# Banded multi-head attention encoder layer followed by a top-two mixture of experts

A Trainium2 kernel in raw Bass, and a series of changes to it. Each change is traced through the code, then its result is given.

`attention_block` walks 32 sequences in groups of four as a software pipeline over all five engines, with one program per engine and explicit semaphores for every dependency between them. It writes the attention output, scatters the normalised rows into `rows` by chosen expert, and leaves a tile plan in `row_of` and `expert_of`. `expert_block` then handles 71 tiles of 128 rows: `sp` loads a tile into a ring of four `x` buffers, ScalarE's `split` and VectorE's `low` write its high and low parts into one of two `x_cat` buffers, and TensorE transposes them and multiplies by the expert's weights. ScalarE applies the gelu, VectorE adds the bias and weighs the row, and GpSimd adds the result into `out` by token number. Counts on semaphores such as `x_hi`, `x_lo`, `xT_mm`, `y_done` and `added` order each reuse of a buffer.

## The inputs

The reference program's inputs, by name, type and shape:

~~~text
x: int32 [32, 128]
mask_BS_i1_0: int32 [32, 128]
fside_BSS_graph: float32 [32, 128, 128]
L0_tok_tok_emb: float32 [30522, 192]
L0_tok_seg_emb: float32 [2, 192]
L0_tok_pos_emb: float32 [128, 192]
L0_tok_dense_w: float32 [192, 192]
L0_tok_dense_b: float32 [192]
L0_tok_ln_gamma: float32 [192]
L0_tok_ln_beta: float32 [192]
L0_attn_Wq: float32 [192, 768]
L0_attn_bq: float32 [768]
L0_attn_Wk: float32 [192, 768]
L0_attn_bk: float32 [768]
L0_attn_Wv: float32 [192, 768]
L0_attn_bv: float32 [768]
L0_attn_Wo: float32 [768, 192]
L0_attn_bo: float32 [192]
L0_ffn_Wr: float32 [8, 192]
L0_ffn_Wi: float32 [8, 768, 192]
L0_ffn_bi: float32 [8, 768]
L0_ffn_Wo: float32 [8, 192, 768]
L0_ffn_bo: float32 [8, 192]
~~~

## The kernel

This version passes the check below. Parts that the changes do not touch are left out, as marked.

~~~python
import concourse.bass as bass
from concourse import mybir
from contextlib import ExitStack
f32 = mybir.dt.float32
f32r = mybir.dt.float32r
bf16 = mybir.dt.bfloat16
i32 = mybir.dt.int32
u32 = mybir.dt.uint32
ALU = mybir.AluOpType
ACT = mybir.ActivationFunctionType
AX = mybir.AxisListType
P = 128
B, S, D = 32, 128, 192
DC = D // 2
NH, HD = 12, 64
A = NH * HD
HALF = 32
BAND = 2 * HALF + 1
G = 4
NG = B // G
SLOT = HALF + S
PITCH = NH * SLOT
HEAD_PAIRS = ((0, 4), (4, 6))
NE, F = 8, 768
FC = F // P
T = B * S
REGION = T + P
ROW = D + 2
NOWHERE = NE * REGION
TILES = (2 * T + NE * (P - 1)) // P
NO_TOKEN = 2 * T
STEPS = T // P
EARLY, CONSTANTS = 6, 24
KC = 5
TERMS = ((0, 0), (1, 1), (2, 2), (0, 3), (3, 4))
def wait_apart(eng, passed, sem, value):
    if not isinstance(value, int):
        value = eng.to_reg(value)
        eng.wait_ge(passed, 1)
    if not isinstance(value, int) or value > 0:
        eng.wait_ge(sem, value)
def exists(m):
    return not isinstance(m, int) or 0 <= m < B
def wait_count(eng, sem, value):
    if not isinstance(value, int) or value > 0:
        eng.wait_ge(sem, value)
def attention_block(nc, dram, shared):
# ... lines 48 to 51 left out
    with ctx:
        def sb(name, shape, dt=f32):
            return ctx.enter_context(nc.sbuf_tensor(name, shape, dt))
        def sem(name):
            return ctx.enter_context(nc.semaphore(name))
# ... lines 57 to 105 left out
        v = sb("v", [P, G, A])
        score = [sb(f"score{k}", [P, NH, S]) for k in range(2)]
        prob = [sb(f"prob{k}", [P, NH, S]) for k in range(4)]
        zeros = prob[3][:].rearrange("p (o h) s -> p o (h s)", o=2)[:, 0, :]
        bias_row = {m: s_[:].rearrange("p (o h) s -> p o (h s)", o=2)[:, o, :]
                    for m, s_, o in (("q", score[0], 0), ("k", score[0], 1), ("v", score[1], 0))}
        band_max = sb("band_max", [P, NH])
        band_max0 = [sb(f"band_max0_{k}", [P, NH]) for k in range(2)]
        e_zero = [sb(f"e_zero{k}", [P, NH]) for k in range(2)]
        band_sum = sb("band_sum", [P, NH])
        denom = sb("denom", [P, NH])
        r_denom = sb("r_denom", [P, NH])
        p_zero = sb("p_zero", [P, NH])
        probT = sb("probT", [P, NH, S])
        oT = sb("oT", [P, A // P, S])
        h2 = [sb(f"h2_{k}", [P, D]) for k in range(2)]
# ... lines 122 to 124 left out
        rstd2 = sb("rstd2", [P, 1])
        row_a = [sb(f"row_a{k}", [P, ROW]) for k in range(2)]
        row_b = [sb(f"row_b{k}", [P, ROW]) for k in range(2)]
        x2T = sb("x2T", [DC, 2, S])
        logits = sb("logits", [P, NE])
# ... lines 130 to 140 left out
        pick2 = sb("pick2", [P, NE])
        pos_f = sb("pos_f", [P, 2])
        pos = [sb(f"pos{k}", [P, 2], i32) for k in range(2)]
        expert_no = sb("expert_no", [P, NE])
        tile_no = sb("tile_no", [P, TILES])
        base = sb("base", [P, NE])
        count = sb("count", [P, NE])
        over = sb("over", [P, NE, STEPS])
        tiles = sb("tiles", [P, NE])
        upto = [sb(f"upto{k}", [P, NE]) for k in range(4)]
        jump = sb("jump", [P, NE])
        owner = sb("owner", [P, TILES])
        passed, jumps = (s_[:].rearrange("p h s -> p (h s)")[:, 0:TILES * NE].rearrange("p (t e) -> p t e", e=NE)
                         for s_ in score)
        offset = sb("offset", [P, TILES])
        row_f = sb("row_f", [P, TILES])
        ps_s = ctx.enter_context(nc.psum_tensor("ps_s", [P, 1024], f32))
        ps_probT = [ctx.enter_context(nc.psum_tensor(f"ps_probT{i}", [P, 512], f32)) for i in range(2)]
        ps_o = ctx.enter_context(nc.psum_tensor("ps_o", [P, 1024], f32))
        ps_a = ctx.enter_context(nc.psum_tensor("ps_a", [P, 512], f32))
        ps_x = ctx.enter_context(nc.psum_tensor("ps_x", [P, 512], f32))
        ps_score = ps_s[:].rearrange("p (o i s) -> p o i s", o=2, s=S)
        ps_qk = [ps_s[:, 0:512], ps_s[:, 512:1024]]
        ps_oT = ps_o[:, 0:A].rearrange("p (c s) -> p c s", s=S)
        ps_attn = ps_o[:, A:A + D]
        ps_logits = ps_x[:, 0:NE]
# ... lines 167 to 174 left out
        const_in = sem("const_in")
        ids_in = sem("ids_in")
        w_in = {m: sem(f"w{m}_in") for m in "qkv"}
        pad_zero = sem("pad_zero")
        setup_pool = sem("setup_pool")
        setup_dve = sem("setup_dve")
        later = sem("later")
        plan = sem("plan")
        zeros_out = sem("zeros_out")
        raw_in = sem("raw_in")
        raw_hi_done = sem("raw_hi_done")
        raw_lo_done = sem("raw_lo_done")
        split_out = sem("split_out")
        w_hi = sem("w_hi")
        w_lo = sem("w_lo")
        wv_lo = sem("wv_lo")
        graph_in = [sem(f"graph_in{k}") for k in range(G)]
        tok_in = [sem(f"tok_in{k}") for k in range(G)]
        staged = sem("staged")
        seg_done = sem("seg_done")
        emb_done = sem("emb_done")
        agg_mm = sem("agg_mm")
        agg_ev = sem("agg_ev")
        proj_mm = sem("proj_mm")
        h0_done = sem("h0_done")
# ... lines 200 to 205 left out
        x_done = sem("x_done")
        x_lo = sem("x_lo")
        xt_mm = sem("xt_mm")
        xt_ev = sem("xt_ev")
# ... lines 210 to 245 left out
        def bcast(row):
            return bass.AP(row.tensor, row.offset, [[0, P]] + list(row.ap))
        def all_heads(stat, w=BAND):
            return stat[:].unsqueeze(2).broadcast_to([P, NH, w])
        def low_part_of(m, raw, eng, done):
            i = "qkv".index(m)
            flat = raw[:].rearrange("p a b -> p (a b)")
            before_this = 3 if m == "k" else 0
            eng.wait_ge(w_hi, 3 * i + 3)
            eng.tensor_tensor(w_split[m][:, 3, :], flat[:, 0:A], w_split[m][:, 0, :].bitcast(f32),
# ... lines 256 to 262 left out
        def _(sp):
# ... lines 264 to 268 left out
            def load_graph(n, k):
                sp.dma_start(graph[k][:], graphT[n]).then_inc(graph_in[k], 16)
# ... lines 271 to 289 left out
            sp.wait_ge(setup_pool, CONSTANTS)
            sp.dma_start(shear[0:P * PITCH].rearrange("(n h m) -> n h m", h=NH, m=SLOT)[:, :, 0:HALF],
                         prob[0][:, :, 0:HALF]).then_inc(pad_zero, 16)
            sp.dma_start(shear[P * PITCH:P * PITCH + HALF].rearrange("(o m) -> o m", o=1),
                         prob[0][0:1, 0, 0:HALF]).then_inc(pad_zero, 16)
            sp.dma_start(dram["w_up"][:, 4, 64:P, :].rearrange("e p f -> p e f"),
                         zeros[0:64].unsqueeze(1).broadcast_to([64, NE, F])).then_inc(zeros_out, 16)
            sp.wait_ge(pad_zero, 32)
            def store_h2(m, k):
                wait_apart(sp, setup_pool, h2_done, 3 * m + 1)
                sp.dma_start(out[bass.ds(m * S, S), :], h2[k % 2][:]).then_inc(out_free[k % 2], 16)
            def shift(c, k):
                wait_apart(sp, setup_pool, score_ev, 2 * c + 2)
                sp.dma_start(shear[0:P * PITCH].rearrange("(n h m) -> n h m", h=NH, m=SLOT)[:, :, HALF:SLOT],
                             score[k % 2][:]).then_inc(shear_out, 16)
                wait_apart(sp, setup_pool, shear_out, 16 * c + 16)
                wait_apart(sp, setup_pool, probT_mm, 3 * c - 9)
                if isinstance(c, int) and c == 3:
                    sp.wait_ge(zeros_out, 16)
                sp.dma_start(prob[k][:, :, 0:BAND],
                             bass.AP(shear.tensor, 0, [[PITCH + 1, P], [SLOT, NH], [1, BAND]])).then_inc(band_in, 16)
            def load_raw(e, c):
                value = 176 * e + 64 * c
                if not isinstance(value, int) or value > 0:
                    wait_apart(sp, setup_pool, split_out, value)
                sp.dma_start(up_raw[0:DC], dram["wi"][bass.ds(e, 1), c * DC:(c + 1) * DC, :].rearrange("o p f -> (o p) f")
                             ).then_inc(raw_in, 16)
                if c:
                    sp.dma_start(up_raw[DC:DC + 1], dram["bi"][bass.ds(e, 1), :]).then_inc(raw_in, 16)
            def store_split(e, c):
                wait_apart(sp, setup_pool, raw_lo_done, 2 * e + c + 1)
                hi, lo = up_hi, up_raw
                if c == 0:
                    parts = ((hi, 0, 96, 0, 0), (hi, 0, 64, 1, 64), (hi, 64, 96, 2, 0), (lo, 0, 96, 3, 0))
                else:
                    parts = ((hi, 0, 32, 0, 96), (hi, 32, 96, 1, 0), (hi, 0, 96, 2, 32), (lo, 0, 32, 3, 96),
                             (lo, 32, 96, 4, 0), (hi, 96, 97, 4, 64), (lo, 96, 97, 4, 96))
                for src, r0, r1, chunk, at in parts:
                    sp.dma_start(dram["w_up"][bass.ds(e, 1), chunk, at:at + r1 - r0, :].rearrange("o p f -> (o p) f"),
                                 src[r0:r1].bitcast(f32)).then_inc(split_out, 16)
            def group(g):
                n = 4 * g
                if exists(n + 4):
                    for k in range(G):
                        wait_apart(sp, setup_pool, agg_mm, n + k + 1)
                        load_graph(n + 4 + k, k)
                for k in range(G):
                    c = n + k
                    if exists(c - 4):
                        store_h2(c - 4, k)
                    if exists(c - 1):
                        wait_apart(sp, setup_pool, band_in, 16 * c)
                    if exists(c - 2) and k % 2 == 0:
                        store_split(*((g, 0) if k else (g - 1, 1)))
                    if exists(c):
                        shift(c, k)
                    if exists(c) and k % 2 == 0:
                        load_raw(g, k // 2)
            group(0)
            group(1)
            with sp.Fori(2, NG - 1) as g:
                group(g)
            group(NG - 1)
            group(NG)
            group(NG + 1)
            sp.wait_ge(split_out, 176 * NE)
            for k in range(2):
                sp.wait_ge(out_free[k], 16 * (B // 2 + 1))
        @block.gpsimd
        def _(pool):
# ... lines 360 to 368 left out
            def gather(k):
                pool.indirect_dma_start(tok[k][:], None, dram["tok_emb"],
                                        bass.IndirectOffsetOnAxis(ap=ids4[:, k:k + 1], axis=0)).then_inc(tok_in[k], 16)
            for k in range(G):
# ... lines 373 to 389 left out
            def rstd(var_sem, value, mv, ve, out_, eps, done, n):
                wait_apart(pool, setup_pool, var_sem, value)
                pool.tensor_scalar(ve[:], mv[:, 1:2], eps, None, ALU.add).then_inc(done, 1)
                wait_apart(pool, setup_pool, done, 2 * n + 1)
                pool.tensor_tensor(out_[:], ve[:], minus_half[:], ALU.pow).then_inc(done, 1)
            def rstd0(a):
                rstd(h0_done, 3 * a + 3, h_mv, h_ve, h_rstd, 1e-12, h0_rstd, a)
            def affine(a, k):
                wait_apart(pool, setup_pool, hn_done, a + 1)
                pool.tensor_tensor(hg[:], hn[:], gamma[:], ALU.mult).then_inc(h1_done, 1)
                wait_apart(pool, setup_pool, h1_done, 2 * a + 1)
                pool.tensor_tensor(h1[k % 2][:], hg[:], beta[:], ALU.add).then_inc(h1_done, 1)
# ... lines 402 to 405 left out
            def rstd1_(a):
                rstd(h1_stat, 2 * a + 2, mv1, ve1, rstd1, 1e-5, h1_rstd, a)
            def low_part(a, k):
                wait_apart(pool, setup_pool, x_done, 3 * a + 3)
                flat = x_cat[k % 2][:].rearrange("p c s -> p (c s)")
                pool.tensor_tensor(flat[:, D:2 * D], x_full[:], flat[:, 0:D], ALU.subtract).then_inc(x_lo, 1)
            def stage_seg(g):
                wait_apart(pool, setup_pool, seg_done, 4 * g + 4)
# ... lines 414 to 426 left out
            def rstd2_(n):
                rstd(h2_done, 3 * n + 3, mv2, ve2, rstd2, 1e-5, h2_rstd, n)
            def scatter(n, k):
# ... lines 430 to 434 left out
                for row, free, c in ((row_a, rowa_free, 0), (row_b, rowb_free, 1)):
                    pool.indirect_dma_start(rows, bass.IndirectOffsetOnAxis(ap=pos[k % 2][:, c:c + 1], axis=0),
                                            row[k % 2][:], None).then_inc(free[k % 2], 16)
            pool.wait_ge(staged, 2)
            embed(0, 0)
# ... lines 440 to 450 left out
            made(pool.tensor_copy(token_no[:], token_i[:]))
            made(pool.tensor_scalar(route[:], expert_no[:], float(REGION), None, ALU.mult))
            made(pool.memset(ones_bf[:], 1.0))
            made(pool.memset(before[:], 1.0))
# ... lines 455 to 482 left out
            pool.tensor_copy(tile_no[:], tile_i[:]).then_inc(later, 1)
            pool.tensor_scalar(base[:], expert_no[:], float(REGION), None, ALU.mult).then_inc(later, 1)
            pool.tensor_copy(step[:], step_i[:]).then_inc(later, 1)
            pool.memset(filler[:, D + 1:D + 2], float(NO_TOKEN)).then_inc(later, 1)
            pool.wait_ge(later, 4)
            pool.tensor_scalar(tile_row[:], tile_no[:], float(P), None, ALU.mult).then_inc(later, 1)
            pool.wait_ge(emb_done, 2 * G)
            pool.tensor_copy(ids4[:], ids[:, G:2 * G]).then_inc(staged, 1)
# ... lines 491 to 493 left out
            def group(g):
                n = 4 * g
                a = n + 4
                more = exists(a)
                if more:
                    stage_seg(g)
                for k in range(G):
                    c = n + k
                    first = (0, 1, 3, 3)[k]
                    if exists(c - 1):
                        subtract_max(c - 1, (k + 3) % G)
                    if more and k == 0:
                        embed(a, 0)
                    if more and k:
                        low_part(a + (0, 0, 1, 3)[k], (0, 0, 1, 3)[k])
                    if more and k == 2:
                        affine(a + 2, 2)
                    if exists(c - 5):
                        scatter(c - 5, (k + 3) % G)
                    if more and k < 2:
                        embed(a + k + 1, k + 1)
                        rstd0(a + k)
                        affine(a + k, k)
                    if more and k == 2:
                        rstd1_(a + 2)
                        rstd0(a + 3)
                    if exists(c - 3):
                        rstd2_(c - 3)
                    if more and k == 0:
                        rstd1_(a)
                        keep(a, 0)
                    if more and k == 1:
                        rstd0(a + 2)
                        rstd1_(a + 1)
                        keep(a + 1, 1)
                        embed(a + 3, 3)
                    if more and k == 2:
                        affine(a + 3, 3)
                        keep(a + 2, 2)
                        low_part(a + 2, 2)
                        rstd1_(a + 3)
                        keep(a + 3, 3)
                    if more and k == 3:
                        stage_ids(g)
                        for j in range(G):
                            gather(j)
                    if exists(n) and k in (1, 3):
                        low_raw(g, k // 2)
# ... lines 542 to 614 left out
            def x2_t(n):
                act.wait_ge(x2T_mm, n + 1)
                act.activation(x2T[:], ps_x2T, ACT.Copy).then_inc(x2T_ev, 1)
# ... lines 618 to 639 left out
            def group(g):
                n = 4 * g
                a = n + 4
                more = exists(a)
                for k in range(G):
                    c = n + k
                    first = (0, 1, 3, 3)[k]
                    k1, k2, k3 = (k + 3) % G, (k + 2) % G, (k + 1) % G
                    if more and k == 0:
                        act.wait_ge(staged, 2 * g + 4)
                        segment(a, 0)
                    if more and k < 3:
                        segment(a + k + 1, k + 1)
                    if exists(c):
                        scores(c, k, (0,))
                    if exists(c - 3):
                        prob_t(c - 3, k3, 1)
                    if exists(c):
                        v_low(c, k)
                    if exists(n) and k in (1, 3):
                        high_raw(g, k // 2)
                    if exists(c - 4):
                        x2_t(c - 4)
                    if exists(c):
                        scores(c, k, (1,))
                    if more and k < 3:
                        agg(a + first)
                    if exists(c - 1):
                        exps(c - 1, k1)
                    if exists(c - 3):
                        prob_t(c - 3, k3, 2)
                        o_t(c - 3, 0)
                    if more and k == 3:
                        x_t(a + 2, 2)
                    if exists(c - 3):
                        o_t(c - 3, 1)
                    if more and k:
                        x_t(a + (0, 0, 1, 3)[k], (0, 0, 1, 3)[k])
                    if more and k == 1:
                        agg(a + 2)
                    if more and k == 3:
                        qk(g + 1, 0)
                    if exists(c - 2):
                        fill(c - 2, k2)
                    if exists(c - 4):
                        copy_row(c - 4, k)
                        exp_gap(c - 4)
                    if more and k == 3:
                        for t in range(1, 6):
                            qk(g + 1, t)
# ... lines 690 to 697 left out
        def _(dve):
# ... lines 699 to 706 left out
            def norm0(a):
                dve.wait_ge(h0_rstd, 2 * a + 2)
                dve.tensor_scalar(hn[:], h0[:], h_mv[:, 0:1], h_rstd[:, 0:1], ALU.subtract, ALU.mult).then_inc(hn_done, 1)
            def stat1(a, k):
                dve.wait_ge(h1_done, 2 * a + 2)
# ... lines 712 to 714 left out
            def x_parts(a, k):
# ... lines 716 to 719 left out
                dve.tensor_scalar(cat[:, 0:D].bitcast(f32r), h1[k % 2][:], mv1[:, 0:1], rstd1[:, 0:1],
                                  ALU.subtract, ALU.mult).then_inc(x_done, 1)
                dve.tensor_scalar(cat[:, 2 * D:2 * D + 64].bitcast(f32r), h1[k % 2][:, P:D], mv1[:, 0:1], rstd1[:, 0:1],
                                  ALU.subtract, ALU.mult).then_inc(x_done, 1)
                dve.tensor_scalar(x_full[:], h1[k % 2][:], mv1[:, 0:1], rstd1[:, 0:1],
                                  ALU.subtract, ALU.mult).then_inc(x_done, 1)
            def qk(g, t):
                dve.wait_ge(qk_mm[1], 6 * g + t + 1)
# ... lines 728 to 733 left out
            def maximum(n, k):
# ... lines 735 to 737 left out
                dve.wait_ge(max_done, 2 * n + 1)
                dve.tensor_scalar(band_max0[k % 2][:], band_max[:], 0.0, None, ALU.max).then_inc(max_done, 1)
            def normalise(n, k):
                dve.wait_ge(exp_done, 2 * n + 2)
# ... lines 742 to 744 left out
                dve.scalar_tensor_tensor(denom[:], e_zero[k % 2][:], float(S - BAND), band_sum[:],
                                         ALU.mult, ALU.add).then_inc(norm_done, 1)
                dve.wait_ge(norm_done, 5 * n + 2)
                dve.reciprocal(r_denom[:], denom[:]).then_inc(norm_done, 1)
                dve.wait_ge(norm_done, 5 * n + 3)
                wait_count(dve, fill_done, n)
                dve.tensor_tensor(p_zero[:], e_zero[k % 2][:], r_denom[:], ALU.mult).then_inc(norm_done, 1)
                dve.tensor_tensor(band, band, all_heads(r_denom), ALU.mult).then_inc(norm_done, 1)
            def prob_t(n, k):
                dve.wait_ge(probT_mm, 3 * n + 1)
                dve.tensor_copy(probT[:, 0:4, :], ps_probT[(3 * k) % 2][:].rearrange("p (h s) -> p h s", s=S)).then_inc(probT_ev, 1)
            def residual2(n, k):
                dve.wait_ge(attn_mm, n + 1)
# ... lines 758 to 765 left out
            def norm2(n, k):
                dve.wait_ge(h2_rstd, 2 * n + 2)
                dve.wait_ge(rowa_free[k % 2], 8 * (n - k) + 16 * (k // 2) + 16)
                dve.tensor_scalar(row_a[k % 2][:, 0:D], h2[k % 2][:], mv2[:, 0:1], rstd2[:, 0:1],
                                  ALU.subtract, ALU.mult).then_inc(x2_done, 1)
            def choose(n):
                dve.wait_ge(logit_mm, n + 1)
# ... lines 773 to 779 left out
                dve.wait_ge(choice, 8 * n + 4)
                dve.tensor_scalar(is_1[:], expert_no[:], top_f[:, 0:1], None, ALU.is_equal).then_inc(choice, 1)
                dve.tensor_scalar(is_2[:], expert_no[:], top_f[:, 1:2], None, ALU.is_equal).then_inc(choice, 1)
                dve.wait_ge(choice, 8 * n + 6)
                dve.tensor_tensor(is_any[:], is_1[:], is_2[:], ALU.add).then_inc(choice, 1)
                dve.tensor_tensor(gap[:], top[:, 1:2], top[:, 0:1], ALU.subtract).then_inc(choice, 1)
            def place(n, k):
# ... lines 787 to 790 left out
                dve.wait_ge(placed, 9 * n + 1)
                dve.tensor_tensor(pick1[:], where[:], is_1[:], ALU.mult).then_inc(placed, 1)
                dve.tensor_tensor(pick2[:], where[:], is_2[:], ALU.mult).then_inc(placed, 1)
                dve.wait_ge(placed, 9 * n + 3)
                dve.tensor_reduce(pos_f[:, 0:1], pick1[:], AX.X, ALU.add).then_inc(placed, 1)
# ... lines 796 to 799 left out
                dve.wait_ge(e_gap_done, n + 1)
                dve.tensor_scalar(one_e[:], e_gap[:], 1.0, None, ALU.add).then_inc(placed, 1)
                dve.wait_ge(placed, 9 * n + 7)
                dve.reciprocal(row_a[k % 2][:, D:D + 1], one_e[:]).then_inc(placed, 1)
                dve.wait_ge(placed, 9 * n + 8)
                dve.tensor_tensor(row_b[k % 2][:, D:D + 1], row_a[k % 2][:, D:D + 1], e_gap[:], ALU.mult).then_inc(placed, 1)
            dve.sem_inc(rank_free, 1)
            for s_ in out_free:
# ... lines 808 to 826 left out
            def group(g):
                n = 4 * g
                a = n + 4
                more = exists(a)
                for k in range(G):
                    c = n + k
                    first = (0, 1, 3, 3)[k]
                    k1, k2, k3 = (k + 3) % G, (k + 2) % G, (k + 1) % G
                    if exists(c - 3):
                        prob_t(c - 3, k3)
                    if exists(c - 1):
                        maximum(c - 1, k1)
                    if exists(c - 5):
                        place(c - 5, k1)
                    if exists(c - 4):
                        norm2(c - 4, k)
                    if more and k == 2:
                        norm0(a + 2)
                    if exists(c):
                        v_high(c, k)
                    if more and k:
                        x_parts(a + (0, 0, 1, 3)[k], (0, 0, 1, 3)[k])
                    if exists(c - 2):
                        normalise(c - 2, k2)
                    if more and k == 2:
                        stat1(a + 2, 2)
                    if more and k < 3:
                        residual(a + first, first)
                    if exists(c - 4):
                        choose(c - 4)
                    if more and k == 3:
                        qk(g + 1, 0)
                    if more and k < 3:
                        norm0(a + first)
                    if exists(c - 3):
                        residual2(c - 3, k3)
                    if more and k == 3:
                        qk(g + 1, 1)
                    if more and k == 2:
                        x_parts(a + 2, 2)
                    if more and k == 1:
                        residual(a + 2, 2)
                    if more and k < 3:
                        stat1(a + first, first)
                    if more and k == 3:
                        for t in range(2, 6):
                            qk(g + 1, t)
# ... lines 874 to 885 left out
            def per_expert(t_):
                return t_[:].unsqueeze(1).broadcast_to([P, TILES, NE])
# ... lines 888 to 909 left out
        def _(pe):
# ... lines 911 to 921 left out
            def project(a):
# ... lines 923 to 925 left out
                mm.then_inc(proj_mm, 1)
            def turn_x(a, k, c=None):
                pe.wait_ge(x_lo, a + 1)
                wait_count(pe, xt_ev, a)
                if c is not None:
                    pe.wait_ge(v_ev[1], c + 1)
                    if exists(c - 4):
                        pe.wait_ge(choice, 8 * c - 31)
                for c in range(4):
                    mm = pe.transpose(ps_x[:, c * S:(c + 1) * S], x_cat[k % 2][:, c, :], ident[:])
                mm.then_inc(xt_mm, 1)
# ... lines 937 to 978 left out
            def turn_prob(n, k, u):
                i = 3 * k + u
                if u == 2:
                    pe.wait_ge(probT_ev, n + 1)
                else:
                    wait_count(pe, probT2_ev, 2 * n - 1 + u)
                if u == 0:
# ... lines 986 to 990 left out
            def weigh(n, k, u):
                if u == 0:
                    pe.wait_ge(probT_ev, n + 1)
                else:
                    pe.wait_ge(probT2_ev, 2 * n + u)
                if u == 0:
# ... lines 997 to 1000 left out
                for h in range(4 * u, 4 * u + 4):
                    r = 64 * (h % 2)
                    mm = pe.matmul(ps_oT[r:r + 64, h // 2, :], v[:, k, h * HD:(h + 1) * HD], probT[:, h, :],
                                   start=True, stop=True)
                if u:
# ... lines 1006 to 1034 left out
            for k in range(G + 2):
                if k < G:
                    mix(k, k, None)
                    project(k)
                if k == 2:
# ... lines 1040 to 1047 left out
            def group(g):
# ... lines 1049 to 1051 left out
                for k in range(G):
                    c = n + k
                    first = (0, 1, 3, 3)[k]
                    k3 = (k + 1) % G
                    mixed = [a + j for j in (0, 1, 3, 4)] if more else [B] * 4
                    turned = [a + j for j in (0, 0, 1, 2)] if more else [B] * 4
                    if exists(c - 3):
                        turn_prob(c - 3, k3, 0)
# ... lines 1060 to 1108 left out
def expert_block(nc, dram, shared):
    route, ident, tile_row, step, filler, row_of, expert_of, end_of = shared
    out, rows = dram["out"], dram["rows"]
    ctx = ExitStack()
    with ctx:
        def sb(name, shape, dt=f32):
            return ctx.enter_context(nc.sbuf_tensor("ffn_" + name, shape, dt))
        def sem(name):
            return ctx.enter_context(nc.semaphore("ffn_" + name))
        w_in = sb("w_in", [P, NE, KC, F], f32r)
        w_out = sb("w_out", [P, NE, FC, D])
        out_b = sb("out_b", [P, NE, D])
        RING = 4
        x = [sb(f"x{k}", [P, ROW]) for k in range(RING)]
        tail = [sb(f"tail{k}", [P, ROW - D]) for k in range(RING)]
        x_cat = [sb(f"x_cat{k}", [P, 4, P]) for k in range(2)]
        xT = [sb(f"xT{k}", [P, 4, P], f32r) for k in range(2)]
        h = [sb(f"h{k}", [P, F]) for k in range(2)]
        hT = sb("hT", [P, FC, P])
        y = [sb(f"y{k}", [P, D]) for k in range(2)]
        yw = [sb(f"yw{k}", [P, D]) for k in range(2)]
        token = [sb(f"token{k}", [P, 1], i32) for k in range(2)]
        ps_xT = ctx.enter_context(nc.psum_tensor("ps_xT", [P, 512], f32))
        ps_h = [ctx.enter_context(nc.psum_tensor(f"ps_h{k}", [P, 1024], f32)) for k in range(2)]
        ps_hT = ctx.enter_context(nc.psum_tensor("ps_hT", [P, 1024], f32))
        ps_y = ctx.enter_context(nc.psum_tensor("ps_y", [P, 512], f32))
        w_in_sem = [sem(f"w_in{e}") for e in range(NE)]
        w_ready = sem("w_ready")
        b_ready = sem("b_ready")
        x_hi = sem("x_hi")
        x_lo = sem("x_lo")
        started = sem("started")
        made_d = sem("made_d")
        filled = sem("filled")
        x_in = [sem(f"x_in{k}") for k in range(RING)]
        xT_mm = sem("xT_mm")
        xT_ev = sem("xT_ev")
# ... lines 1146 to 1149 left out
        y_mm = sem("y_mm")
        y_done = sem("y_done")
        added = sem("added")
        block = ctx.enter_context(nc.Block())
        def load_expert(eng, e):
            eng.dma_start(w_in[:, e].bitcast(f32), dram["w_up"][e].rearrange("c p f -> p c f")).then_inc(w_in_sem[e], 16)
            eng.dma_start(w_out[:, e], dram["wout"][e].rearrange("(c p) n -> p c n", p=P)).then_inc(w_in_sem[e], 16)
# ... lines 1157 to 1161 left out
        def _(sp):
            sp.sem_inc(started, 1)
            load_expert(sp, 0)
            sp.dma_start(out_b[:], bass.AP(dram["bo"].tensor, 0, [[0, P], [D, NE], [1, D]])).then_inc(b_ready, 16)
            fill_rows(sp, range(0, NE, 2))
            sp.dma_start(rows[NOWHERE:NOWHERE + P, :], filler[:]).then_inc(filled, 16)
            sp.wait_ge(filled, 16 * (NE + 1))
            def load(t, k):
                at = sp.value_load(row_of[0:1, bass.ds(t, 1)], min_val=0, max_val=NOWHERE)
                sp.dma_start(x[k][:], rows[bass.ds(at, P), :]).then_inc(x_in[k], 16)
            for k in range(RING):
                load(k, k)
            for e in range(2, NE):
                load_expert(sp, e)
            with sp.Fori(0, TILES // RING - 1) as r:
                for k in range(RING):
                    t = RING * r + k
                    wait_apart(sp, started, x_lo, 2 * t + 2)
                    load(t + RING, k)
            for t in range(TILES // RING * RING, TILES):
                sp.wait_ge(x_lo, 2 * (t - RING) + 2)
                load(t, t % RING)
        @block.gpsimd
        def _(pool):
            for e in range(NE):
                pool.wait_ge(w_in_sem[e], 32)
                pool.sem_inc(w_ready, 1)
            def add(t, k):
                wait_apart(pool, started, y_done, 3 * t + 3)
                pool.indirect_dma_start(out, bass.IndirectOffsetOnAxis(ap=token[k][:], axis=0), yw[k][:], None,
                                        bounds_check=T - 1, oob_is_err=False, compute_op=ALU.add).then_inc(added, 16)
                wait_apart(pool, started, added, 16 * t + 16)
            with pool.Fori(0, TILES // 2) as r:
                for k in range(2):
                    add(2 * r + k, k)
            add(TILES - 1, (TILES - 1) % 2)
        @block.scalar
        def _(act):
            load_expert(act, 1)
            fill_rows(act, range(1, NE, 2))
            def split(t, k, kx):
                act.wait_ge(x_in[kx], 16 * (t // RING) + 16 if isinstance(t, int) else 4 * (t - kx) + 16)
                wait_count(act, xT_mm, t - 1)
                cat = x_cat[k][:].rearrange("p c s -> p (c s)")
                act.activation(cat[:, 0:D].bitcast(f32r), x[kx][:, 0:D], ACT.Copy).then_inc(x_hi, 1)
                act.activation(cat[:, 2 * D:2 * D + 64].bitcast(f32r), x[kx][:, P:D], ACT.Copy).then_inc(x_hi, 1)
            def x_t(t, k):
                act.wait_ge(xT_mm, t + 1)
                act.activation(xT[k][:], ps_xT[:].rearrange("p (c s) -> p c s", s=P), ACT.Copy).then_inc(xT_ev, 1)
            def gelu(t, k):
                act.wait_ge(h_mm, t + 1)
                act.activation(h[k][:], ps_h[k][:, 0:F], ACT.Gelu).then_inc(gelu_done, 1)
            act.wait_ge(made_d, 4)
            split(0, 0, 0)
            split(1, 1, 1)
            x_t(0, 0)
            x_t(1, 1)
            split(2, 0, 2)
            gelu(0, 0)
            def turn(t, k, kx):
                gelu(t, k)
                x_t(t + 1, 1 - k)
                split(t + 2, k, kx)
            with act.Fori(0, (TILES - 3) // 4) as r:
                for k in range(4):
                    turn(4 * r + 1 + k, (k + 1) % 2, (k + 3) % 4)
            for t in range((TILES - 3) // 4 * 4 + 1, TILES - 2):
                turn(t, t % 2, (t + 2) % 4)
            gelu(TILES - 2, (TILES - 2) % 2)
            x_t(TILES - 1, (TILES - 1) % 2)
            gelu(TILES - 1, (TILES - 1) % 2)
        @block.vector
        def _(dve):
            for k in range(2):
                dve.memset(x_cat[k][:, 3, 64:P], 0.0).then_inc(made_d, 1)
                dve.wait_ge(made_d, 2 * k + 1)
                dve.memset(x_cat[k][:, 3, 64:P:32], 1.0).then_inc(made_d, 1)
            def low(t, k, kx):
                dve.wait_ge(x_hi, 2 * t + 2)
                cat = x_cat[k][:].rearrange("p c s -> p (c s)")
                dve.tensor_tensor(cat[:, D:2 * D], x[kx][:, 0:D], cat[:, 0:D], ALU.subtract).then_inc(x_lo, 1)
                if not isinstance(t, int) or t >= RING:
                    dve.wait_ge(y_done, 3 * t + 3 - 3 * RING)
                dve.tensor_copy(tail[kx][:], x[kx][:, D:ROW]).then_inc(x_lo, 1)
            def h_t(t):
                for half in range(2):
                    dve.wait_ge(hT_mm, 2 * t + half + 1)
                    c0, c1 = ((0, 4), (4, 6))[half]
                    dve.tensor_copy(hT[:, c0:c1, :], ps_hT[:, c0 * P:c1 * P].rearrange("p (c s) -> p c s", s=P)).then_inc(hT_ev, 1)
            def add_bias(t, k):
                e = dve.value_load(expert_of[0:1, bass.ds(t, 1)], min_val=0, max_val=NE - 1)
                dve.wait_ge(y_mm, t + 1)
                dve.tensor_tensor(y[k][:], ps_y[:, k * 256:k * 256 + D],
                                  out_b[:, bass.ds(e, 1), :].rearrange("p o n -> p (o n)"), ALU.add).then_inc(y_done, 1)
            def weigh(t, k, kx):
                dve.wait_ge(y_done, 3 * t + 1)
                if not isinstance(t, int) or t >= 2:
                    dve.wait_ge(added, 16 * t - 16)
                dve.tensor_scalar(yw[k][:], y[k][:], tail[kx][:, 0:1], None, ALU.mult).then_inc(y_done, 1)
                dve.tensor_copy(token[k][:], tail[kx][:, 1:2]).then_inc(y_done, 1)
            def turn(t, k):
                low(t + 2, k % 2, (k + 2) % 4)
                add_bias(t - 1, (k - 1) % 2)
                h_t(t)
                weigh(t - 1, (k - 1) % 2, (k - 1) % 4)
            low(0, 0, 0)
            low(1, 1, 1)
            dve.wait_ge(b_ready, 16)
            low(2, 0, 2)
            h_t(0)
            for t in range(1, 4):
                turn(t, t % 4)
            with dve.Fori(1, (TILES - 2) // 4) as r:
                for k in range(4):
                    turn(4 * r + k, k)
            for t in range((TILES - 2) // 4 * 4, TILES - 2):
                turn(t, t % 4)
            for t in range(TILES - 2, TILES):
                add_bias(t - 1, (t - 1) % 2)
                h_t(t)
                weigh(t - 1, (t - 1) % 2, (t - 1) % 4)
            add_bias(TILES - 1, (TILES - 1) % 2)
            weigh(TILES - 1, (TILES - 1) % 2, (TILES - 1) % 4)
        @block.tensor
        def _(pe):
            def turn_x(t, k):
                pe.wait_ge(x_lo, 2 * t + 1)
                wait_count(pe, xT_ev, t)
                for c in range(4):
                    mm = pe.transpose(ps_xT[:, c * P:(c + 1) * P], x_cat[k][:, c, :], ident[:])
                mm.then_inc(xT_mm, 1)
            def expert(t):
                return pe.value_load(expert_of[0:1, bass.ds(t, 1)], min_val=0, max_val=NE - 1)
            def up(t, k, e):
                pe.wait_ge(w_ready, e + 1)
                pe.wait_ge(xT_ev, t + 1)
                for c0, c1 in ((0, 512), (512, F)):
                    for i, (cx, cw) in enumerate(TERMS):
                        mm = pe.matmul(ps_h[k][:, c0:c1], xT[k][:, cx, :],
                                       w_in[:, bass.ds(e, 1), cw, c0:c1].rearrange("p o f -> p (o f)"),
                                       start=i == 0, stop=i == KC - 1)
                mm.then_inc(h_mm, 1)
            def turn_h(t, k):
                for half, (c0, c1) in enumerate(((0, 4), (4, 6))):
                    if half == 0:
                        pe.wait_ge(gelu_done, t + 1)
                    for c in range(c0, c1):
                        mm = pe.transpose(ps_hT[:, c * P:(c + 1) * P], h[k][:, c * P:(c + 1) * P], ident[:])
                    mm.then_inc(hT_mm, 1)
            def down(t, k, e):
                for c in range(FC):
                    if c in (0, 4):
                        pe.wait_ge(hT_ev, 2 * t + (1 if c == 0 else 2))
                    mm = pe.matmul(ps_y[:, k * 256:k * 256 + D], hT[:, c, :],
                                   w_out[:, bass.ds(e, 1), c, :].rearrange("p o n -> p (o n)"),
                                   start=c == 0, stop=c == FC - 1)
                mm.then_inc(y_mm, 1)
            turn_x(0, 0)
            turn_x(1, 1)
            up(0, 0, expert(0))
            def turn(t, k):
                turn_h(t - 1, k)
                up(t, (k + 1) % 2, expert(t))
                e = expert(t - 1)
                turn_x(t + 1, k)
                down(t - 1, k, e)
            for t in (1, 2, 3, 4):
                turn(t, (t - 1) % 2)
            with pe.Fori(0, (TILES - 3 - 4) // 4) as r:
                for k in range(4):
                    turn(4 * r + 5 + k, k % 2)
            for t in range(5 + (TILES - 3 - 4) // 4 * 4, TILES - 1):
                turn(t, (t - 1) % 2)
            turn_h(TILES - 2, (TILES - 2) % 2)
            up(TILES - 1, (TILES - 1) % 2, expert(TILES - 1))
            down(TILES - 2, (TILES - 2) % 2, expert(TILES - 2))
            turn_h(TILES - 1, (TILES - 1) % 2)
            down(TILES - 1, (TILES - 1) % 2, expert(TILES - 1))
def tower(nc, dram):
    with ExitStack() as ctx:
        def sb(name, shape, dt=f32):
            return ctx.enter_context(nc.sbuf_tensor(name, shape, dt))
        shared = [sb("route", [P, NE]), sb("ident", [P, P]), sb("tile_row", [P, TILES]), sb("step", [P, STEPS]),
                  sb("filler", [P, ROW]), sb("row_of", [P, TILES], i32), sb("expert_of", [P, TILES], i32),
                  sb("end_of", [P, NE], i32)]
        attention_block(nc, dram, shared)
        expert_block(nc, dram, shared)
def kernel(x, mask_BS_i1_0, fside_BSS_graph, L0_tok_tok_emb, L0_tok_seg_emb, L0_tok_pos_emb, L0_tok_dense_w,
# ... lines 1350 to 1355 left out
    def turned(a, *axes):
        return np.ascontiguousarray(np.transpose(np.asarray(a), axes))
    def as_is(a):
        return np.ascontiguousarray(np.asarray(a))
# ... lines 1360 to 1369 left out
    dram = {n: nc.dram_tensor(f"in_{n}", a.shape, mb.dt.from_np(a.dtype), kind="ExternalInput").ap()
            for n, a in arrays.items()}
    dram["out"] = nc.dram_tensor("out_rows", (T, D), f32, kind="ExternalOutput").ap()
    dram["shear"] = nc.dram_tensor("shear", (P * PITCH + HALF,), f32, kind="Internal").ap()
    dram["w_up"] = nc.dram_tensor("w_up", (NE, KC, P, F), f32, kind="Internal").ap()
    dram["rows"] = nc.dram_tensor("rows", (NOWHERE + P, ROW), f32, kind="Internal").ap()
# ... lines 1376 to 1379 left out
~~~

## The check

Each version is built for the chip and then run in the instruction-level simulator with its race detector on. The run must end, and the outputs must be finite and agree with the reference within bounds. A version can fail by a data race (a PSUM bank conflict among them), a semaphore race, a deadlock, NaN or inf, wrong values, a read of memory that it has not written, or a refusal by the build. The simulator fills memory that was never written with NaN and refuses most reads of bytes that still belong to an earlier tile.

## Change 1, to the kernel above

~~~diff
--- before.py
+++ after.py
@@ -1120,7 +1120,6 @@
         out_b = sb("out_b", [P, NE, D])
         RING = 4
         x = [sb(f"x{k}", [P, ROW]) for k in range(RING)]
-        tail = [sb(f"tail{k}", [P, ROW - D]) for k in range(RING)]
         x_cat = [sb(f"x_cat{k}", [P, 4, P]) for k in range(2)]
         xT = [sb(f"xT{k}", [P, 4, P], f32r) for k in range(2)]
         h = [sb(f"h{k}", [P, F]) for k in range(2)]
@@ -1176,10 +1175,10 @@
             with sp.Fori(0, TILES // RING - 1) as r:
                 for k in range(RING):
                     t = RING * r + k
-                    wait_apart(sp, started, x_lo, 2 * t + 2)
+                    wait_apart(sp, started, y_done, 3 * t + 3)
                     load(t + RING, k)
             for t in range(TILES // RING * RING, TILES):
-                sp.wait_ge(x_lo, 2 * (t - RING) + 2)
+                sp.wait_ge(y_done, 3 * (t - RING) + 3)
                 load(t, t % RING)
         @block.gpsimd
         def _(pool):
@@ -1240,9 +1239,6 @@
                 dve.wait_ge(x_hi, 2 * t + 2)
                 cat = x_cat[k][:].rearrange("p c s -> p (c s)")
                 dve.tensor_tensor(cat[:, D:2 * D], x[kx][:, 0:D], cat[:, 0:D], ALU.subtract).then_inc(x_lo, 1)
-                if not isinstance(t, int) or t >= RING:
-                    dve.wait_ge(y_done, 3 * t + 3 - 3 * RING)
-                dve.tensor_copy(tail[kx][:], x[kx][:, D:ROW]).then_inc(x_lo, 1)
             def h_t(t):
                 for half in range(2):
                     dve.wait_ge(hT_mm, 2 * t + half + 1)
@@ -1257,8 +1253,8 @@
                 dve.wait_ge(y_done, 3 * t + 1)
                 if not isinstance(t, int) or t >= 2:
                     dve.wait_ge(added, 16 * t - 16)
-                dve.tensor_scalar(yw[k][:], y[k][:], tail[kx][:, 0:1], None, ALU.mult).then_inc(y_done, 1)
-                dve.tensor_copy(token[k][:], tail[kx][:, 1:2]).then_inc(y_done, 1)
+                dve.tensor_scalar(yw[k][:], y[k][:], x[kx][:, D:D + 1], None, ALU.mult).then_inc(y_done, 1)
+                dve.tensor_copy(token[k][:], x[kx][:, D + 1:D + 2]).then_inc(y_done, 1)
             def turn(t, k):
                 low(t + 2, k % 2, (k + 2) % 4)
                 add_bias(t - 1, (k - 1) % 2)
@@ -1285,7 +1281,7 @@
         @block.tensor
         def _(pe):
             def turn_x(t, k):
-                pe.wait_ge(x_lo, 2 * t + 1)
+                pe.wait_ge(x_lo, t + 1)
                 wait_count(pe, xT_ev, t)
                 for c in range(4):
                     mm = pe.transpose(ps_xT[:, c * P:(c + 1) * P], x_cat[k][:, c, :], ident[:])
~~~

The change removes the `tail` buffers and their copy in `low`, so `weigh` reads columns `D` and `D + 1` straight from `x[kx]`, and it rewrites the waits on `x_lo` and `y_done` to match. Two things are to be checked: whether every read of `x[kx]` for a tile precedes its reload on `sp`, and whether the reload's `y_done` wait closes no cycle with `low` and `weigh`.

Tile `t` lies in `x[t % 4]`. Its readers are the two activations of `split(t)`, the subtract in `low(t)` and the two instructions of `weigh(t)`. `low(t)` waits for `x_hi` at `2 * t + 2`, so both activations are done. `add_bias(t)` waits for `y_mm`, which lies behind `turn_x(t)` and its `x_lo` at `t + 1`; one increment per tile makes that the subtract of `low(t)`. `y_done` rises once in `add_bias` and twice in `weigh`, so `3 * t + 3` counts the last read of tile `t` before `sp` reloads.

The reload for tile `t + 4` needs `weigh(t)`, in VectorE's `turn(t + 1)`. That turn opens with `low(t + 3)`, in another slot, whose load waited for `y_done` no further than `weigh(t - 1)` of the turn before. `add_bias(t)` needs `down(t)` and `h_t(t + 1)` needs `turn_h(t + 1)`; up to there TensorE transposes tiles through `t + 2`. ScalarE supplies `gelu(t + 1)` before `split(t + 3)`, and `added` at `16 * t - 16` needs only older tiles. Tile `t + 4` is first wanted one turn later, so no cycle closes.

Verdict: it passes the check.

Result: the version passed the check.

## Change 2, to the kernel above

~~~diff
--- before.py
+++ after.py
@@ -1257,8 +1257,8 @@
                 dve.wait_ge(y_done, 3 * t + 1)
                 if not isinstance(t, int) or t >= 2:
                     dve.wait_ge(added, 16 * t - 16)
-                dve.tensor_scalar(yw[k][:], y[k][:], tail[kx][:, 0:1], None, ALU.mult).then_inc(y_done, 1)
-                dve.tensor_copy(token[k][:], tail[kx][:, 1:2]).then_inc(y_done, 1)
+                dve.tensor_scalar(yw[k][:], y[k][:], x[kx][:, D:D + 1], None, ALU.mult).then_inc(y_done, 1)
+                dve.tensor_copy(token[k][:], x[kx][:, D + 1:D + 2]).then_inc(y_done, 1)
             def turn(t, k):
                 low(t + 2, k % 2, (k + 2) % 4)
                 add_bias(t - 1, (k - 1) % 2)
~~~

The change makes `weigh` read the weight and the token number from columns `D` and `D + 1` of `x[kx]`, where it read `tail[kx]` before. Two things are to be checked: whether `x[kx]` already holds tile `t`'s row when `weigh` reads it, and whether the `x_lo` wait on `sp` holds the reload of `x[kx]` until `weigh` has finished reading.

Tile `t`'s load raises `x_in[kx]`, which `split(t)` awaits. `low(t)` then waits for `x_hi`, `turn_x(t)` for `x_lo`, and the matmuls lead through `y_mm` to `add_bias(t)`. `weigh(t)` waits for `y_done` at `3 * t + 1`, the increment of that `add_bias`. So tile `t`'s row has arrived in `x[kx]` before `weigh` reads it.

On `sp` the reload waits for `x_lo` at `2 * t + 2`. Those increments are the subtract and the `tail` copy of `low(t)`; `weigh` adds to `y_done`, not to `x_lo`. Take tile 0. After `low(0, 0, 0)` the count is 2 and `sp` may issue the load of tile 4 into `x[0]`. VectorE still has `low(1)`, `low(2)`, `h_t(0)` and, in `turn(1)`, `low(3)`, `add_bias(0)` and `h_t(1)` ahead of `weigh(0)`.

The load writes all 194 columns, so it replaces columns 192 and 193, the weight and the token number. The waits of `weigh` on `y_done` and `added` do not order that DMA. The `tensor_scalar` of `weigh(0)` reads `x[0]` while the reload may be writing it.

Verdict: it fails with a data race.

Result: the version failed with a data race.

~~~text
RaceCondition: Single-core race (core 0)
READ(ffn_x0) without proper synchronization with prior op WRITE(ffn_x0) that updates ffn_x_in0 to 32, but this READ only waited on ffn_x_in0 >= 16. The prior op is SDMA packets on HWDGE queue of SP (qSPDynamicHW) engines 0,1,2,3,4,5,6,7,8,9,10,11,12,13,14,15 (#297 on engine 0).
Prior Instruction I-6540 :  SP DMACopy out=[dt.float32@ffn_x0_set:[[194, 128], [1, 194]], R64[SP_bcreg0_lo:SP_bcreg0_hi]] in=[dt.float32@rows_set:R[SP_tmp_6538][[194, 128], [1, 194]], R64[SP_bcreg0_lo:SP_bcreg0_hi]] queue=qSPDynamicHW mode=Copy oob_is_err=True cce_op=AluOpType.bypass single_packet=False ant_dge_precooked=True  update:S[ffn_x_in0]+=16
[cut]
~~~

## Change 3, on top of change 1

~~~diff
--- before.py
+++ after.py
@@ -1281,7 +1281,7 @@
         @block.tensor
         def _(pe):
             def turn_x(t, k):
-                pe.wait_ge(x_lo, t + 1)
+                pe.wait_ge(x_lo, 2 * t + 1)
                 wait_count(pe, xT_ev, t)
                 for c in range(4):
                     mm = pe.transpose(ps_xT[:, c * P:(c + 1) * P], x_cat[k][:, c, :], ident[:])
@@ -1316,11 +1316,11 @@
             turn_x(1, 1)
             up(0, 0, expert(0))
             def turn(t, k):
+                e_down, e_up = expert(t - 1), expert(t)
                 turn_h(t - 1, k)
-                up(t, (k + 1) % 2, expert(t))
-                e = expert(t - 1)
+                up(t, (k + 1) % 2, e_up)
                 turn_x(t + 1, k)
-                down(t - 1, k, e)
+                down(t - 1, k, e_down)
             for t in (1, 2, 3, 4):
                 turn(t, (t - 1) % 2)
             with pe.Fori(0, (TILES - 3 - 4) // 4) as r:
~~~

The change makes `turn_x` await `x_lo` at `2 * t + 1` instead of `t + 1`, and reads both expert numbers at the top of the tensor engine's `turn`. Two things are to be checked: whether `e_down` and `e_up` keep their values until `down` and `up` use them, and whether `low` can raise `x_lo` to `2 * t + 1` without progress that depends on this `turn_x`.

`expert(t)` is a `value_load` of one column of `expert_of`; `e_down` takes column `t - 1` and `e_up` column `t`. Between the loads and their uses stand `turn_h`, `up` and `turn_x`, whose bodies consist of waits, transposes and matmuls. The two names are bound once per `turn`, so both values last until `up` and `down` take them.

In the version it starts from, `low` raises `x_lo` once per tile, at its subtract. `turn_x(0, 0)` asks for 1, which `low(0)` gives, and brings `xT_mm` to 1. `turn_x(1, 1)` now asks for 3, so it needs `low(0)`, `low(1)` and `low(2)`.

`low(2, 0, 2)` waits for `x_hi` at 6, while `split(0)` and `split(1)` give 4. The missing two come from `split(2, 0, 2)`, which ScalarE reaches only after `x_t(1, 1)`. That call waits for `xT_mm` at 2, and the second increment belongs to `turn_x(1, 1)`. TensorE waits at `x_lo` 2 of 3, VectorE at `x_hi` 4 of 6 and ScalarE at `xT_mm` 1 of 2, each for the next: a deadlock before the first `turn`.

Verdict: it deadlocks.

Result: the version deadlocked.

~~~text
DeadlockException: Deadlock detected!
simulate(): machine quiescent with 10 timeline(s) still parked — deadlock:
  Core 0: PE waits for DVE, DVE waits for ACT, ACT waits for PE.
  The program has branches, so an instruction said to be still to come may never run.
  Core 0: PE is stuck at I-7291 (EventSemaphore, just before kernel.py:1287): ffn_x_lo (Sem198) is 2 and must be >= 3. DVE I-6892 (TensorTensor, kernel.py:1241) would add 1, but DVE is stuck at it; 8 more instructions would add to it.
  Core 0: DVE is stuck at I-6892 (TensorTensor, kernel.py:1241): ffn_x_hi (Sem197) is 4 and must be >= 6. ACT I-6809 (Activation, kernel.py:1205) would add 1, but comes 2 instructions after I-6806, where ACT is stuck; 9 more instructions would add to it.
[cut]
~~~
